# Layer-1 graph product: a third message slot, the cached product split in two from the second group on, and an earlier reload of the first streamed tile

A Trainium2 kernel in raw Bass, reviewed for correctness before it was run.

## The reference

~~~python
import numpy as np
import jax
import jax.numpy as jnp
def _softmax(x, axis=-1):
    return jax.nn.softmax(x, axis=axis)
def _gelu(x):
    return jax.nn.gelu(x, approximate=True)
def _silu(x):
    return jax.nn.silu(x)
def _sigmoid(x):
    return jax.nn.sigmoid(x)
def _layernorm(x, axis=-1, eps=1e-05):
    m = jnp.mean(x, axis=axis, keepdims=True)
    v = jnp.var(x, axis=axis, keepdims=True)
    return (x - m) / jnp.sqrt(v + eps)
def _scatter_add(tgt, idx, src, axis=0):
    return tgt.at[idx].add(src)
def _segment_sum(src, seg, n):
    return jax.ops.segment_sum(src, seg, n)
kernel_name = 'mk_adj_ffn_d2_adj_r2_410dcb'
def setup_inputs(seed: int=0):
    np.random.seed(seed)
    _w = jnp.asarray
    def _rec_inputs():
        import jax
        import jax.numpy as jnp
        _gk = jax.random.key(seed)
        x = -0.0005207 + 1.001 * jax.random.normal(jax.random.fold_in(_gk, 1), (4096, 128), jnp.float32)
        _a = jax.random.bernoulli(jax.random.fold_in(_gk, 2), 0.000976562, (4096, 4096))
        _a = jnp.logical_or(_a, jnp.swapaxes(_a, -1, -2))
        _a = jnp.logical_or(_a, jnp.eye(4096, dtype=bool))
        _af = _a.astype(jnp.float32)
        _af = _af * jax.random.uniform(jax.random.fold_in(_gk, 3), (4096, 4096), jnp.float32, 0.05, 1)
        adj = _af
        return (x, adj)
    x, adj = _rec_inputs()
    def _L0_gnn_setup():
        import jax, jax.numpy as jnp
        import numpy as np
        N = 4096
        F_IN = 128
        F_OUT = 128
        key = jax.random.key(seed)
        k_x, k_adj, k_kernel, k_bias, k_beta = jax.random.split(key, 5)
        x = jax.random.normal(k_x, (N, F_IN), dtype=jnp.float32)
        adj = jax.random.uniform(k_adj, (N, N), dtype=jnp.float32)
        limit = float(np.sqrt(6.0 / (F_IN + F_OUT)))
        kernel = jax.random.uniform(k_kernel, (F_IN, F_OUT), dtype=jnp.float32, minval=-limit, maxval=limit)
        bias = 0.01 * jax.random.normal(k_bias, (F_OUT,), dtype=jnp.float32)
        beta = 0.01 * jax.random.normal(k_beta, (N,), dtype=jnp.float32)
        return {'x': x, 'adj': adj, 'kernel': kernel, 'bias': bias, 'beta': beta}
    _L0_gnn_all = _L0_gnn_setup()
    _L0_gnn_in = {k: v for k, v in _L0_gnn_all.items() if k in ('kernel', 'bias', 'beta')}
    del _L0_gnn_all
    def _L0_ffn_setup():
        import jax, jax.numpy as jnp
        import numpy as np
        E = 8
        K = 2
        D = 128
        H = 256
        DOUT = 128
        EPS = 1e-05
        key = jax.random.key(seed)
        ks = jax.random.split(key, 9)
        s = 0.02
        return {'x': jax.random.normal(ks[0], (4, 4096, D), jnp.float32), 'gamma': 1.0 + 0.05 * jax.random.normal(ks[1], (D,), jnp.float32), 'beta': 0.05 * jax.random.normal(ks[2], (D,), jnp.float32), 'Wr': 0.01 * jax.random.normal(ks[3], (D, E), jnp.float32), 'br': jnp.zeros((E,), jnp.float32), 'W1': s * jax.random.normal(ks[4], (E, D, H), jnp.float32), 'b1': s * jax.random.normal(ks[5], (E, H), jnp.float32), 'W2': s * jax.random.normal(ks[6], (E, H, DOUT), jnp.float32), 'b2': s * jax.random.normal(ks[7], (E, DOUT), jnp.float32)}
    _L0_ffn_all = _L0_ffn_setup()
    _L0_ffn_in = {k: v for k, v in _L0_ffn_all.items() if k in ('gamma', 'beta', 'Wr', 'br', 'W1', 'b1', 'W2', 'b2')}
    del _L0_ffn_all
    def _L1_gnn_setup():
        import jax, jax.numpy as jnp
        import numpy as np
        N = 4096
        D = 128
        CUTOFF = 1.0
        MU = 1.0
        SIGMA = 0.5
        def sensitivity(r, mu, sigma):
            return jnp.exp(-(1.0 / r - 1.0 / mu) ** 2 / (2.0 * sigma * sigma))
        key = jax.random.key(seed)
        k_z, k_d, k_w = jax.random.split(key, 3)
        z = jax.random.normal(k_z, (N, D), dtype=jnp.float32)
        dist_matrix = jax.random.uniform(k_d, (N, N), dtype=jnp.float32) * 2.0 + 0.05
        W = jax.random.normal(k_w, (D, D), dtype=jnp.float32)
        B = jnp.zeros((D,), dtype=jnp.float32)
        return {'z': z, 'dist_matrix': dist_matrix, 'W': W, 'B': B}
    _L1_gnn_all = _L1_gnn_setup()
    _L1_gnn_in = {k: v for k, v in _L1_gnn_all.items() if k in ('W', 'B')}
    del _L1_gnn_all
    def _L1_ffn_setup():
        import jax, jax.numpy as jnp
        import numpy as np
        D_MODEL = 128
        EXPERT_DIM = 256
        NUM_EXPERTS = 8
        TOP_K = 2
        SEQ_LEN = 1024
        BATCH = 2
        key = jax.random.key(seed)
        ks = jax.random.split(key, 8)
        s = 0.02
        x = jax.random.normal(ks[0], (SEQ_LEN, BATCH, D_MODEL), dtype=jnp.float32)
        Wg = jax.random.normal(ks[1], (D_MODEL, NUM_EXPERTS), dtype=jnp.float32) * s
        bg = jax.random.normal(ks[2], (NUM_EXPERTS,), dtype=jnp.float32) * s
        bias = jnp.zeros((NUM_EXPERTS,), dtype=jnp.float32)
        W1 = jax.random.normal(ks[3], (NUM_EXPERTS, D_MODEL, EXPERT_DIM), dtype=jnp.float32) * s
        b1 = jax.random.normal(ks[4], (NUM_EXPERTS, EXPERT_DIM), dtype=jnp.float32) * s
        W2 = jax.random.normal(ks[5], (NUM_EXPERTS, EXPERT_DIM, D_MODEL), dtype=jnp.float32) * s
        b2 = jax.random.normal(ks[6], (NUM_EXPERTS, D_MODEL), dtype=jnp.float32) * s
        return {'x': x, 'Wg': Wg, 'bg': bg, 'bias': bias, 'W1': W1, 'b1': b1, 'W2': W2, 'b2': b2}
    _L1_ffn_all = _L1_ffn_setup()
    _L1_ffn_in = {k: v for k, v in _L1_ffn_all.items() if k in ('Wg', 'bg', 'bias', 'W1', 'b1', 'W2', 'b2')}
    del _L1_ffn_all
    return {'x': x, 'adj': adj, 'L0_gnn_kernel': _L0_gnn_in['kernel'], 'L0_gnn_bias': _L0_gnn_in['bias'], 'L0_gnn_beta': _L0_gnn_in['beta'], 'L0_ffn_gamma': _L0_ffn_in['gamma'], 'L0_ffn_beta': _L0_ffn_in['beta'], 'L0_ffn_Wr': _L0_ffn_in['Wr'], 'L0_ffn_br': _L0_ffn_in['br'], 'L0_ffn_W1': _L0_ffn_in['W1'], 'L0_ffn_b1': _L0_ffn_in['b1'], 'L0_ffn_W2': _L0_ffn_in['W2'], 'L0_ffn_b2': _L0_ffn_in['b2'], 'L1_gnn_W': _L1_gnn_in['W'], 'L1_gnn_B': _L1_gnn_in['B'], 'L1_ffn_Wg': _L1_ffn_in['Wg'], 'L1_ffn_bg': _L1_ffn_in['bg'], 'L1_ffn_bias': _L1_ffn_in['bias'], 'L1_ffn_W1': _L1_ffn_in['W1'], 'L1_ffn_b1': _L1_ffn_in['b1'], 'L1_ffn_W2': _L1_ffn_in['W2'], 'L1_ffn_b2': _L1_ffn_in['b2']}
def reference(x, adj, L0_gnn_kernel, L0_gnn_bias, L0_gnn_beta, L0_ffn_gamma, L0_ffn_beta, L0_ffn_Wr, L0_ffn_br, L0_ffn_W1, L0_ffn_b1, L0_ffn_W2, L0_ffn_b2, L1_gnn_W, L1_gnn_B, L1_ffn_Wg, L1_ffn_bg, L1_ffn_bias, L1_ffn_W1, L1_ffn_b1, L1_ffn_W2, L1_ffn_b2):
    import jax
    import jax.numpy as jnp
    def _L0_gnn_ref(x, adj, kernel, bias, beta):
        import jax, jax.numpy as jnp
        import numpy as np
        N = 4096
        F_IN = 128
        F_OUT = 128
        scale = jnp.reciprocal(jnp.sum(adj, axis=1) + beta)
        agg = adj @ x + beta[:, None] * x
        return scale[:, None] * agg @ kernel + bias
    def _L0_ffn_ref(x, gamma, beta, Wr, br, W1, b1, W2, b2):
        import jax, jax.numpy as jnp
        import numpy as np
        E = 8
        K = 2
        D = 128
        H = 256
        DOUT = 128
        EPS = 1e-05
        mu = jnp.mean(x, axis=-1, keepdims=True)
        var = jnp.mean(jnp.square(x - mu), axis=-1, keepdims=True)
        xn = (x - mu) * jax.lax.rsqrt(var + EPS) * gamma + beta
        logits = jnp.einsum('bsd,de->bse', xn, Wr) + br
        top_vals, top_idx = jax.lax.top_k(logits, K)
        w = jax.nn.softmax(top_vals, axis=-1)
        w_full = jnp.einsum('bsk,bske->bse', w, jax.nn.one_hot(top_idx, E, dtype=w.dtype))
        y = jnp.zeros(x.shape[:-1] + (DOUT,), x.dtype)
        for e in range(E):
            h = jax.nn.gelu(jnp.einsum('bsd,dh->bsh', xn, W1[e]) + b1[e], approximate=False)
            y_e = jnp.einsum('bsh,hd->bsd', h, W2[e]) + b2[e]
            y = y + y_e * w_full[..., e, None]
        return y
    def _L1_gnn_ref(z, dist_matrix, W, B):
        import jax, jax.numpy as jnp
        import numpy as np
        N = 4096
        D = 128
        CUTOFF = 1.0
        MU = 1.0
        SIGMA = 0.5
        def sensitivity(r, mu, sigma):
            return jnp.exp(-(1.0 / r - 1.0 / mu) ** 2 / (2.0 * sigma * sigma))
        msg = z @ W + B
        sens = sensitivity(dist_matrix, MU, SIGMA)
        weights = jnp.where(dist_matrix < CUTOFF, sens, 0.0)
        return weights @ msg
    def _L1_ffn_ref(x, Wg, bg, bias, W1, b1, W2, b2):
        import jax, jax.numpy as jnp
        import numpy as np
        D_MODEL = 128
        EXPERT_DIM = 256
        NUM_EXPERTS = 8
        TOP_K = 2
        SEQ_LEN = 1024
        BATCH = 2
        x_flat = x.reshape(-1, D_MODEL)
        gate_logits = x_flat @ Wg + bg + bias
        topk_vals, topk_idx = jax.lax.top_k(gate_logits, TOP_K)
        topk_w = jax.nn.softmax(topk_vals, axis=-1)
        combine = (jax.nn.one_hot(topk_idx, NUM_EXPERTS, dtype=x.dtype) * topk_w[..., None]).sum(axis=1)
        h = jax.nn.relu(jnp.einsum('td,edh->teh', x_flat, W1) + b1)
        y = jnp.einsum('teh,ehd->ted', h, W2) + b2
        out = jnp.einsum('ted,te->td', y, combine)
        return out.reshape(x.shape)
    x = x + _L0_gnn_ref(_layernorm(x, axis=-1), adj, L0_gnn_kernel, L0_gnn_bias, L0_gnn_beta)
    x = x + _L0_ffn_ref(_layernorm(x, axis=-1)[None], L0_ffn_gamma, L0_ffn_beta, L0_ffn_Wr, L0_ffn_br, L0_ffn_W1, L0_ffn_b1, L0_ffn_W2, L0_ffn_b2)[0]
    x = x + _L1_gnn_ref(_layernorm(x, axis=-1), adj, L1_gnn_W, L1_gnn_B)
    x = x + _L1_ffn_ref(_layernorm(x, axis=-1)[None], L1_ffn_Wg, L1_ffn_bg, L1_ffn_bias, L1_ffn_W1, L1_ffn_b1, L1_ffn_W2, L1_ffn_b2)[0]
    return x
_drawn_inputs = setup_inputs
def setup_inputs(seed=0):
    import zlib
    import numpy as np
    out = dict(_drawn_inputs(seed))
    spreads = {'L0_ffn_br': (0.0, 0.1), 'L1_gnn_B': (0.0, 0.412), 'L1_ffn_bias': (0.0, 0.8)}
    factors = {'L0_gnn_bias': 2.693,
     'L0_gnn_beta': 8.0,
     'L0_ffn_gamma': 8.0,
     'L0_ffn_beta': 8.0,
     'L0_ffn_Wr': 3.565,
     'L0_ffn_b1': 8.0,
     'L1_ffn_Wg': 8.0,
     'L1_ffn_bg': 22.095,
     'L1_ffn_W1': 8.0,
     'L1_ffn_b1': 41.12,
     'L1_ffn_W2': 8.0,
     'L1_ffn_b2': 64.0,
     'L0_ffn_b2': 2.728}
    for name, (base, spread) in spreads.items():
        noise = np.random.default_rng([zlib.crc32(name.encode()), seed]).standard_normal(out[name].shape)
        drawn = base * np.exp(spread * noise) if base else spread * noise
        out[name] = jnp.asarray(drawn.astype(out[name].dtype))
    for name, factor in factors.items():
        out[name] = (out[name] * factor).astype(out[name].dtype)
    return out
~~~

## The kernel before

This version passed the check below.

Parts that the change does not touch are left out, as marked.

~~~python
import concourse.bass as bass
from concourse import mybir
from contextlib import ExitStack
def gnn_moe_two_layers(nc, x_t, adj_t, kern0, bias0, beta_t, gamma, beta_ln, wr, br, w1a, b1a, w2a, b2a,
                       wm, bm, wg, bg, gate_bias, w1b, b1b, w2b, b2b, out):
    F32, F32R, U32 = mybir.dt.float32, mybir.dt.float32r, mybir.dt.uint32
    ALU, ACT = mybir.AluOpType, mybir.ActivationFunctionType
    P = 128
    N = adj_t.shape[0]
    D = kern0.shape[0]
    E = wr.shape[1]
    H = w1a.shape[1] // E
    HC = H // P
    T = N // P
    BK = 512
    NB = N // BK
    K4 = BK // P
    EPS = 1e-5
    G = 6
    NG = 5
    S1 = 3
    S2 = 5
    NF = 3
    Q = N // 4
    RV = 192
    assert D == P and T == G * NG + 2 and NB == 8 and HC == 2 and E == 8
    CUTOFF = 1.0
    TINY = 1e-18
    ctx = ExitStack()
    with ctx:
        def sb(name, shape, dt=F32):
            return ctx.enter_context(nc.sbuf_tensor(name, shape, dt))
        def sem(name):
            return ctx.enter_context(nc.semaphore(name))
        TB = N * 4
        ARENA = (nc.sbuf_base + 31) // 32 * 32
        sb("arena", [P, (1 + NG + S2 + 1) * N + 8])
        def at(name, offset, shape, dt=F32):
            return nc.alloc_sbuf_tensor_at(name, shape, dt, offset=offset)
        R_C = ARENA + TB
        R_R = R_C + NG * TB
        R_A = R_R + S2 * TB
        X = at("X", ARENA, [P, N])
# ... lines 44 to 50 left out
        C = at("C", R_C, [P, NG * N])
        R3, R4 = R_R + 3 * TB, R_R + 4 * TB
        ring = [at(f"ring{s}", o, [P, N]) for s, o in enumerate((R_R + TB, R_A, R_R + 2 * TB, R3, R4))]
        AG = at("AG", R_R, [P, N])
        MSG = at("MSG", R_R, [P, N])
# ... lines 56 to 58 left out
        PARTS = ((NF, NF + 2), (NF + 2, NB))
        BB = BK * 4
        o = R_R + 3 * TB
        NP = 4
# ... lines 63 to 68 left out
        XL = at("XL", o, [P, BK])
        XLe = at("XLe", o + BB, [P, BK])
        YS = at("YS", o + 2 * BB, [P, BK])
        AGS = at("AGS", o + 3 * BB, [P, BK])
        xT = at("xT", o + 4 * BB, [P, BK])
        xTe = at("xTe", o + 5 * BB, [P, BK])
        wT = [at(f"wT{s}", o + (6 + s) * BB, [2 * E, BK], F32R) for s in range(2)]
        WBY = E * H * 4
        W1h, W1l, W1raw, W2h, W2l, W2raw = [], [], [], [], [], []
        for L, o in ((0, R_R + TB), (1, R_C)):
            for name, hi, lo, raw, k in (("W1", W1h, W1l, W1raw, 0), ("W2", W2h, W2l, W2raw, 2)):
                hi.append(at(f"{name}h{L}", o + k * WBY, [P, E * H], F32R))
                lo.append(at(f"{name}l{L}", o + (k + 1) * WBY, [P, E * H], F32R))
                raw.append(at(f"{name}raw{L}", o + (k + 1) * WBY, [P, E * H]))
        sel = sb("sel", [2 * E, E * P], F32R)
        ident = sb("ident", [P, P])
        Kw = sb("Kw", [P, D])
        Wm = sb("Wm", [P, D])
        Bm = sb("Bm", [P, D])
        B0 = sb("B0", [P, D])
        Wrt = [sb("Wr", [P, E]), sb("Wg", [P, E])]
        brt = [sb("br_bc", [P, E]), sb("bg_bc", [P, E])]
        gb_bc = sb("gb_bc", [P, E])
        gam = sb("gam", [P, 1])
        bet = sb("bet", [P, 1])
        b1t = [sb("b1_0", [P, E * HC]), sb("b1_1", [P, E * HC])]
        b2r = [sb("b2r0", [2 * E, D]), sb("b2r1", [2 * E, D])]
        b2h = [sb("b2h0", [2 * E, D], F32R), sb("b2h1", [2 * E, D], F32R)]
        b2l = [sb("b2l0", [2 * E, D], F32R), sb("b2l1", [2 * E, D], F32R)]
        btile = sb("btile", [P, T])
        scl = sb("scl", [P, T])
        scratch = sb("scratch", [P, 1])
        scratch_a = sb("scratch_a", [P, 8])
        tiny = sb("tiny", [P, 1])
        minus2 = sb("minus2", [P, 1])
        nhalf = sb("nhalf", [P, 8])
        euler = sb("euler", [P, K4])
        iota8 = sb("iota8", [P, E])
        xs = [sb(f"xs{s}", [P, D]) for s in range(2)]
        st = sb("st", [P, 8, 6])
        ste = sb("ste", [P, K4, 6])
        mve = sb("mve", [P, K4, 2])
        vee = sb("vee", [P, K4])
        rse = sb("rse", [P, K4])
        mv = sb("mv", [P, T, 2])
        ve = sb("ve", [P, T])
        rs = sb("rs", [P, T])
        lg = sb("lg", [P, K4, E])
        mx = sb("mx", [P, K4, 8])
        ix = sb("ix", [P, K4, 8], U32)
        ixf = sb("ixf", [P, 2, K4])
        dm = sb("dm", [P, K4])
        ex = sb("ex", [P, K4])
        sm = sb("sm", [P, K4])
        wp = sb("wp", [P, 2, K4])
        oh = sb("oh", [P, 2, K4, E])
        wf = sb("wf", [P, K4, E])
        wh = sb("wh", [P, K4, E], F32R)
        wcat = sb("wcat", [P, K4, 2 * E])
        bank = ctx.enter_context(nc.psum_tensor("bank", [P, 8, BK], F32))
        MP = bank[:, 0, :]
        ME = bank[:, 1, :]
        YB = bank[:, 2, :]
        GB = bank[:, 3, :]
        HB = [bank[:, 4 + 2 * s:6 + 2 * s, :] for s in range(2)]
        x_in = [sem(f"x_in{c}") for c in range(4)]
        beta_in = sem("beta_in")
        b0_in = sem("b0_in")
        params_in = sem("params_in")
        w_in = [sem("w_in0"), sem("w_in1")]
        w_in2 = sem("w_in2")
        loaded1 = [sem(f"loaded1_{s}") for s in range(S1)]
        loaded2 = [sem(f"loaded2_{s}") for s in range(S2)]
        consts = sem("consts")
        kw_ready = sem("kw_ready")
# ... lines 144 to 204 left out
        msg_staged = sem("msg_staged")
        prod2 = sem("prod2")
        stored = sem("stored")
        def tile(t):
            return bass.ds(t * P, P)
        def blk(b):
            return bass.ds(b * BK, BK)
        M_PRE, M_END = 4, (3, 1)
        N_FIRST = 4
        ROUTE = 10
        def mp_no(L, b, k):
            return b * M_PRE + (L * NB * M_PRE + k)
        def me_no(L, b, k):
            return b * M_END[L] + (L * NB * M_END[0] + k)
        def n_no(L, b):
            return b + L * NB
        def expert_no(L, b, e):
            return b * E + (L * NB * E + e)
        def blocks(eng, body):
            body(0, 0)
# ... lines 225 to 228 left out
        def ahead_of(b, e, par, steps):
            if e + steps < E:
                return b, e + steps, par
            return None if last(b) else (b + 1, e + steps - E, 1 - par)
        def first(b):
            return isinstance(b, int) and b == 0
        def last(b):
            return isinstance(b, int) and b == NB - 1
        def arrival1(g, k):
            return (None, g * 2 + 1, g * 2 + 2, g + 1, g * 2 + 2, g * 2 + 3)[k]
        params = [(Kw[:, :], kern0), (Klast[:, :], kern0[D - 1:D, :].partition_broadcast(P)), (Wm[:, :], wm), (Bm[:, :], bm.partition_broadcast(P)),
                  (Wrt[0][:, :], wr), (Wrt[1][:, :], wg),
# ... lines 241 to 245 left out
        PARAMS = len(params)
        block = ctx.enter_context(nc.Block())
        @block.sync
        def _(sp):
            def load_x(c):
                sp.dma_start(X[:, c * 8 * P:(c + 1) * 8 * P], x_t[:, c * 8 * P:(c + 1) * 8 * P]).then_inc(x_in[c], 16)
            def load1(t, s):
                sp.wait_ge(prod1, t + 1)
                sp.dma_start(ring1[s][:, :], adj_t[tile(t), :]).then_inc(loaded1[s], 16)
            load_x(0)
            load1(0, 0)
            sp.dma_start(btile[:, :], beta_t).then_inc(beta_in, 16)
            sp.dma_start(B0[:, :], bias0.partition_broadcast(P)).then_inc(b0_in, 16)
            for c in range(1, 4):
                load_x(c)
            def group_loads1(g):
                sp.dma_start(C[:, bass.ds(g * N, N)], adj_t[tile(g * G + 1), :]).then_inc(loaded_c, 16)
                for k in range(1, G):
                    load1(g * G + (1 + k), (1 + k) % S1)
                    if first(g) and k == 2:
                        for dst, src in params:
                            sp.dma_start(dst, src).then_inc(params_in, 16)
            group_loads1(0)
            with sp.Fori(1, NG) as g:
                sp.wait_ge(prod1, g * G + (1 + 1))
                group_loads1(g)
            load1(T - 1, (T - 1) % S1)
            sp.dma_start(W1raw[0][:, :], w1a).then_inc(w_in[0], 16)
            sp.dma_start(W2raw[0][:, :], w2a).then_inc(w_in2, 16)
            def load2(t, s):
                sp.dma_start(ring[s][:, :], adj_t[tile(t), :]).then_inc(loaded2[s], 16)
            sp.wait_ge(hid_ready, HC * E * NB)
            load2(2, 0)
            sp.wait_ge(w2_done, NP + E * NB)
            load2(3, 1)
            load2(4, 2)
            load2(5, 3)
            sp.wait_ge(me_free, NB * M_END[0])
            load2(6, 4)
            with sp.Fori(1, NG) as g:
                for k in range(1, G):
                    sp.wait_ge(prod2, g * G + (k - G + 3))
                    load2(g * G + (1 + k), k - 1)
            sp.dma_start(W1raw[1][:, :], w1b).then_inc(w_in[1], 16)
            sp.dma_start(W2raw[1][:, :], w2b).then_inc(w_in[1], 16)
            for s, t in ((0, 0), (1, T - 1)):
                sp.wait_ge(prod2, (NG - 1) * G + (s + 1) + 3)
                load2(t, s)
            def store(b):
                sp.wait_ge(me_free, me_no(1, b, 0) + 1)
                sp.dma_start(out[:, blk(b)], X[:, blk(b)]).then_inc(stored, 16)
            with sp.Fori(0, NB - 1) as b:
                store(b)
            store(NB - 1)
            sp.wait_ge(stored, 16 * NB)
        @block.gpsimd
        def _(pool):
            pool.memset(ident[:, :], 0.0).then_inc(consts, 1)
            pool.memset(seed[:, :], 0.0).then_inc(consts, 1)
            for s in range(2):
                pool.memset(xs[s][:, D - 1:D], 1.0).then_inc(consts, 1)
            pool.memset(tiny[:, :], TINY).then_inc(consts, 1)
            pool.memset(minus2[:, :], -2.0).then_inc(consts, 1)
            pool.memset(nhalf[:, :], -0.5).then_inc(consts, 1)
            pool.memset(euler[:, :], 2.718281828459045).then_inc(consts, 1)
            pool.iota(iota8[:, :], [[1, E]], base=0, channel_multiplier=0,
                      allow_small_or_imprecise_dtypes=True).then_inc(consts, 1)
            pool.wait_ge(consts, 9)
            pool.affine_select(out=ident[:, :], in_=ident[:, :], compare_op=ALU.not_equal, fill=1.0, base=0,
                               pattern=[[-1, P]], channel_multiplier=1).then_inc(consts, 1)
            v = seed[:, :].rearrange("p (e q) -> p e q", q=P)
            for r in range(2):
                if r:
                    pool.wait_ge(consts, 11)
                pool.affine_select(out=v, in_=v, compare_op=ALU.not_equal, fill=1.0, base=-E * r,
                                   pattern=[[-1, E], [0, P]], channel_multiplier=1).then_inc(consts, 1)
            def first_powers(c):
                pool.wait_ge(var_ready, c + 1)
# ... lines 324 to 330 left out
            def stationary(t, s):
                pool.wait_ge(xs_f, t + 1)
                pool.wait_ge(prod1, t + 2)
                pool.tensor_tensor(X[:, tile(t)], X[:, tile(t)], B0[:, :], ALU.add).then_inc(biased, 1)
                pool.tensor_copy(xsh[s][:, :], xs[s][:, :]).then_inc(xs_h, 1)
                pool.wait_ge(xs_h, t + 1)
                pool.tensor_tensor(xsl[s][:, :], xs[s][:, :], xsh[s][:, :].bitcast(F32), ALU.subtract).then_inc(xs_ready, 1)
            first_powers(0)
            pool.wait_ge(b0_in, 16)
# ... lines 340 to 368 left out
            def experts(L):
# ... lines 370 to 375 left out
                pool.wait_ge(evac_a[L], 3)
                pool.wait_ge(evac_v[L], 4)
                pool.wait_ge(mp_ready, mp_no(L, 0, 0) + 1)
                stage(L, 1)
                for e in range(2):
                    low_hidden(L, 0, e)
                def body(b, par):
                    for e in range(E):
                        if e == 0 and not last(b):
                            power(n_no(L, b + 1))
                        if e == 3 and not last(b):
                            gate_exp(L, b + 1)
                        nxt = ahead_of(b, e, par, 2)
                        if nxt:
                            low_hidden(L, *nxt[:2])
                        if e == 1 and L == 0 and not first(b):
                            end(b - 1)
                        if e == 5 and not last(b) and not (isinstance(b, int) and b == NB - 2):
                            pool.wait_ge(mp_ready, mp_no(L, b + 1, 0) + 1)
                            stage(L, b + 2)
                body(0, 0)
                with pool.Fori(0, (NB - 4) // 2) as g:
                    body(g * 2 + 1, 1)
                    body(g * 2 + 2, 0)
                body(NB - 3, 1)
                body(NB - 2, 0)
                body(NB - 1, 1)
                if L == 0:
                    end(NB - 1)
            experts(0)
            def message(k, t, s):
                pool.wait_ge(prod2, k + 1)
                pool.tensor_copy(xs[s][:, :], MSG[:, tile(t)]).then_inc(msg_staged, 1)
            pool.wait_ge(me_free, NB * M_END[0])
            with pool.Fori(0, NG) as g:
                for k in range(G):
                    message(g * G + k, g * G + (1 + k), k % 2)
            message(T - 2, 0, 0)
            message(T - 1, T - 1, 1)
            pool.wait_ge(w_in[1], 32)
            pool.tensor_copy(W1h[1][:, :], W1raw[1][:, :]).then_inc(split1, 1)
            split_low(1, W1h[1], W1l[1], W1raw[1], split1)
            experts(1)
        @block.vector
        def _(dve):
            def settle():
                nc.vector.memset(scratch[:, :], 0.0)
            def norm_stats(n, src, factor, eps):
                settle()
                for k in range(K4):
                    ins = nc.vector.bn_stats(st[:, k, :], src(k))
                ins.then_inc(stats_done, 1)
                dve.wait_ge(stats_done, n + (N_FIRST + 1))
                settle()
                for k in range(K4):
                    ins = nc.vector.bn_aggr(mv[:, k, :], st[:, k, :])
                ins.then_inc(aggr_done, 1)
                dve.wait_ge(aggr_done, n + (N_FIRST + 1))
                nc.vector.tensor_scalar(ve[:, 0:K4], mv[:, 0:K4, 1], factor, eps, ALU.mult, ALU.add).then_inc(var_ready, 1)
            def normalise(n, src):
                dve.wait_ge(rstd_ready, n + (N_FIRST + 1))
                for k in range(K4):
                    ins = nc.vector.tensor_scalar(XL[:, k * P:(k + 1) * P], src(k), mv[:, k, 0:1], rs[:, k:k + 1],
                                                  ALU.subtract, ALU.mult)
                ins.then_inc(normed, 1)
            def end_stats(b):
                settle()
                for k in range(K4):
                    ins = nc.vector.bn_stats(ste[:, k, :], X[:, tile(b * K4 + k)])
                ins.then_inc(e_stats, 1)
                dve.wait_ge(e_stats, b + 1)
                settle()
                for k in range(K4):
# ... lines 449 to 458 left out
            def X_rows(b):
                return lambda k: X[:, tile(b * K4 + k)]
            dve.sem_inc(gated, 2)
            def evacuate(L, banks):
                for b in banks:
                    dve.wait_ge(bank_done[L], b + 1)
                    nc.vector.tensor_copy(AG[:, b * BK:(b + 1) * BK], bank[:, b, :]).then_inc(evac_v[L], 1)
# ... lines 466 to 494 left out
            def prepare(t, s, xslot, arrivals, cached=None):
                if cached is None:
                    dve.wait_ge(loaded1[s], arrivals * 16)
                    block = ring1[s][:, tile(t)]
                else:
                    dve.wait_ge(loaded_c, cached * 16 + 16)
                    block = C[:, bass.ds(cached * N + t * P, P)]
                    nc.vector.tensor_copy(saved[:, :], block).then_inc(c_saved, 1)
                dve.wait_ge(prod1, t + 2)
                nc.vector.tensor_scalar(xs[xslot][:, 0:D - 1], X[:, bass.ds(t * P, D - 1)], mv[:, bass.ds(t, 1), 0],
                                        rs[:, bass.ds(t, 1)], ALU.subtract, ALU.mult).then_inc(xs_f, 1)
                if cached is not None:
                    dve.wait_ge(c_saved, cached + 1)
                nc.vector.scalar_tensor_tensor(block, ident[:, :], btile[:, bass.ds(t, 1)],
                                               block, ALU.mult, ALU.add).then_inc(tile_ready, 1)
            def low_tile(t, s, part, cached=None):
                c = slice(PARTS[part][0] * BK, PARTS[part][1] * BK)
                h = slice(c.start - NF * BK, c.stop - NF * BK)
                src = ring1[s][:, c] if cached is None else C[:, bass.ds(cached * N + c.start, c.stop - c.start)]
                dve.wait_ge(hi1_ready, t * 2 + (part + 1))
                nc.vector.tensor_tensor(lo1[s][:, c], src, hi1[:, h].bitcast(F32), ALU.subtract).then_inc(lo1_ready, 1)
# ... lines 516 to 534 left out
            def group(g):
                for k in range(G):
                    t = 1 + k
                    cached = g if k == 0 else None
                    low_tile(g * G + t, t % S1, 0, cached)
                    low_tile(g * G + t, t % S1, 1, cached)
# ... lines 541 to 545 left out
                    elif isinstance(g, int) and g == NG - 1:
                        prepare(T - 1, (T - 1) % S1, (T - 1) % 2, NG + 1)
                    else:
                        prepare(g * G + (t + 1), (t + 1) % S1, (t + 1) % 2, None, g + 1)
                    cached_piece(g, k, 1)
# ... lines 551 to 572 left out
            def add_graph(L, b):
                u = mp_no(L, b, 0)
                dve.wait_ge(mp_ready, u + 1)
                if L == 0:
                    for k in range(K4):
                        t = b * K4 + k
                        ins = nc.vector.scalar_tensor_tensor(X[:, tile(t)], MP[:, k * P:(k + 1) * P],
                                                             scl[:, bass.ds(t, 1)], X[:, tile(t)], ALU.mult, ALU.add)
                else:
                    ins = nc.vector.tensor_tensor(X[:, blk(b)], MP, X[:, blk(b)], ALU.add)
                ins.then_inc(mp_free, 1)
                dve.wait_ge(mp_free, u + 1)
                if L == 0:
                    norm_stats(n_no(L, b), X_rows(b), 1.0 + EPS, EPS * EPS)
                else:
                    norm_stats(n_no(L, b), X_rows(b), 1.0, EPS)
            def low_part(L, b, par):
# ... lines 590 to 647 left out
            def experts(L):
# ... lines 649 to 662 left out
                def body(b, par):
                    ahead, behind = not last(b), not first(b)
                    for e in range(E):
                        if e == 0 and ahead:
# ... lines 667 to 692 left out
            def mask(u, s, arrivals):
                dve.wait_ge(loaded2[s], arrivals * 16)
                nc.vector.scalar_tensor_tensor(ring[s][:, :], ring[s][:, :], CUTOFF, ring[s][:, :],
                                               ALU.is_lt, ALU.mult).then_inc(masked, 1)
                v = ring[s][:, 0:RV]
                dve.wait_ge(masked, u + 1)
                nc.vector.tensor_scalar(v, v, TINY, None, ALU.add).then_inc(v_tiny, 1)
# ... lines 700 to 702 left out
            def square_streamed(u, s):
                dve.wait_ge(inverse, u + 1)
                dve.wait_ge(v_inverse, u + 1)
                nc.vector.scalar_tensor_tensor(ring[s][:, :], ring[s][:, :], 2.0, ring[s][:, :],
                                               ALU.subtract, ALU.mult).then_inc(square, 1)
            def stream(g):
# ... lines 709 to 723 left out
        def _(act):
# ... lines 725 to 729 left out
            def high_tile(t, s, cached=None):
                act.wait_ge(tile_ready, t + 1)
                for part, (b0, b1) in enumerate(PARTS):
                    if part == 0:
                        act.wait_ge(prod_a, t + 1)
                    else:
                        act.wait_ge(prod1, t + S1)
                    n = (b1 - b0) * BK
# ... lines 738 to 758 left out
            def group(g):
                for k in range(G):
                    high_tile(g * G + (1 + k), (1 + k) % S1, g if k == 0 else None)
                    if k == 0 and not first(g):
                        cached_exp(g - 1, 1)
                    if k == 2:
# ... lines 765 to 791 left out
            def hidden(L, b, e):
                n = expert_no(L, b, e)
                act.wait_ge(w2_done, n + 1)
                for c in range(HC):
                    act.wait_ge(hid_ready, n * 2 + (c + 1))
                    nc.scalar.activation(hid[e % NP][:, c, :], HB[e % 2][:, c, :], ACT.Gelu if L == 0 else ACT.Relu,
                                         bias=b1t[L][:, e * HC + c:e * HC + c + 1]).then_inc(acted, 1)
            def high_hidden(L, b, e):
# ... lines 800 to 803 left out
            def transposed_rows(L, b, par):
                u = mp_no(L, b, 1)
                act.wait_ge(mp_ready, u + 1)
                if L == 0:
                    nc.scalar.activation(xT[:, :], MP, ACT.Identity, scale=gam[:, :], bias=bet[:, :]).then_inc(mp_free, 1)
                else:
                    nc.scalar.activation(xT[:, :], MP, ACT.Copy).then_inc(mp_free, 1)
                act.wait_ge(mp_free, u + 1)
# ... lines 812 to 818 left out
            def invert_first(u, s):
                act.wait_ge(masked, u + 1)
                nc.scalar.activation(ring[s][:, RV:N], ring[s][:, RV:N], ACT.Ln, bias=tiny[:, :]).then_inc(logged, 1)
            def invert_second(u, s):
                act.wait_ge(logged, u + 1)
                nc.scalar.activation(ring[s][:, RV:N], ring[s][:, RV:N], ACT.Exp, scale=-1.0).then_inc(inverse, 1)
            def experts(L):
                transposed_rows(L, 0, 0)
# ... lines 827 to 832 left out
                def body(b, par):
                    ahead, behind = not last(b), not first(b)
                    for e in range(E):
                        nxt = ahead_of(b, e, par, 3)
# ... lines 837 to 856 left out
            def sensitivity(u, s):
                act.wait_ge(square, u + 1)
                nc.scalar.activation(ring[s][:, :], ring[s][:, :], ACT.Exp, scale=-2.0,
                                     bias=minus2[:, :]).then_inc(f_ready, 1)
            def stream(g):
                for s in range(S2):
                    if not (first(g) and s == 0):
                        invert_second(g * S2 + s, s)
                    invert_first(g * S2 + (s + 1), (s + 1) % S2)
                    if not (first(g) and s == 0):
                        sensitivity(g * S2 + (s - 1), (s - 1) % S2)
            stream(0)
# ... lines 869 to 879 left out
        def _(pe):
            pe.sem_inc(prod1, S1)
            pe.sem_inc(prod_a, 1)
            pe.sem_inc(w2_done, NP)
            pe.sem_inc(prod2, 2)
            def graph_rows(L, b):
                pe.wait_ge(staged, b + (NB * L + 1))
                if not (first(b) and L == 0):
                    pe.wait_ge(mp_free, mp_no(L, b, 0))
                for k in range(K4):
                    a = AGS[:, k * P:(k + 1) * P]
                    if L == 0:
                        ins = nc.tensor.matmul(MP[:, k * P:(k + 1) * P], a, Kw[:, :], start=True, stop=True)
                    else:
                        ins = nc.tensor.transpose(MP[:, k * P:(k + 1) * P], a, ident[:, :])
                ins.then_inc(mp_ready, 1)
            def product(xslot, adj, start, stop):
                for b in range(NB):
                    ins = nc.tensor.matmul(bank[:, b, :], xs[xslot][:, :], adj[:, b * BK:(b + 1) * BK],
                                           start=start, stop=stop)
                    if stop:
                        ins.then_inc(bank_done[1], 1)
                        if b == 3:
                            early_rows(1)
                return ins
            def early_rows(L):
                if L == 0:
# ... lines 907 to 909 left out
                if L == 0:
                    for k in range(K4):
                        ins = nc.tensor.transpose(ME[:, k * P:(k + 1) * P], AGS[:, k * P:(k + 1) * P], ident[:, :])
                    ins.then_inc(sums_ready, 1)
            def graph1(t, s, x, start=False, stop=False, cached=None):
                pe.wait_ge(tile_ready, t + 1)
                for b in range(NF):
                    src = (ring1[s][:, b * BK:(b + 1) * BK] if cached is None
                           else C[:, bass.ds(cached * N + b * BK, BK)])
                    ins = nc.tensor.matmul(bank[:, b, :], xs[x][:, :], src, start=start, stop=stop)
                    if stop:
                        ins.then_inc(bank_done[0], 1)
                pe.wait_ge(xs_ready, t + 1)
                for part, (b0, b1) in enumerate(PARTS):
                    pe.wait_ge(lo1_ready, t * 2 + (part + 1))
                    for b in range(b0, b1):
                        h = hi1[:, (b - NF) * BK:(b - NF + 1) * BK]
                        nc.tensor.matmul(bank[:, b, :], xsh[x][:, :], h, start=start, stop=False)
                        nc.tensor.matmul(bank[:, b, :], xsl[x][:, :], h, start=False, stop=False)
                        ins = nc.tensor.matmul(bank[:, b, :], xsh[x][:, :], lo1[s][:, b * BK:(b + 1) * BK],
                                               start=False, stop=stop)
                        if stop:
                            ins.then_inc(bank_done[0], 1)
                    if stop and part == 0:
                        early_rows(0)
                    if not stop:
                        ins.then_inc(prod_a if part == 0 else prod1, 1)
            graph1(0, 0, 0, start=True)
            with pe.Fori(0, NG) as g:
                for k in range(G):
                    t = 1 + k
                    graph1(g * G + t, t % S1, t % 2, cached=g if k == 0 else None)
            graph1(T - 1, (T - 1) % S1, (T - 1) % 2, stop=True)
            def row_sums():
# ... lines 944 to 966 left out
            def transpose_output(L, b):
                pe.wait_ge(y_out, b + (NB * L + 1))
                if not (first(b) and L == 0):
                    pe.wait_ge(me_free, me_no(L, b, 0))
                for k in range(K4):
# ... lines 972 to 985 left out
            def up(L, b, e, par):
# ... lines 987 to 990 left out
                for c in range(HC):
                    pe.wait_ge(acted, n * 2 + (c + 1))
                    w = slice((e * HC + c) * P, (e * HC + c + 1) * P)
                    nc.tensor.matmul(HB[s][:, c, :], W1h[L][:, w], XTh[par][:, :], start=True, stop=False)
                    nc.tensor.matmul(HB[s][:, c, :], W1h[L][:, w], XTl[par][:, :], start=False, stop=False)
                    nc.tensor.matmul(HB[s][:, c, :], W1l[L][:, w], XTh[par][:, :], start=False,
                                     stop=True).then_inc(hid_ready, 1)
            def gate(L, b, e, par):
# ... lines 999 to 1003 left out
            def output_bias(L, b, par):
                if not (first(b) and L == 0):
                    pe.wait_ge(y_out, b + NB * L)
                nc.tensor.matmul(YB, b2h[L][:, :], wT[par][:, :], start=True, stop=False)
                nc.tensor.matmul(YB, b2l[L][:, :], wT[par][:, :], start=False, stop=False)
            def down(L, b, e):
                n = expert_no(L, b, e)
                pe.wait_ge(hi_ready, n + 1)
                for c in range(HC):
                    w = slice((e * HC + c) * D, (e * HC + c + 1) * D)
                    nc.tensor.matmul(YB, W2h[L][:, w], hhi[e % 2][:, c, :], start=False, stop=False)
                    nc.tensor.matmul(YB, W2l[L][:, w], hhi[e % 2][:, c, :], start=False, stop=False)
                for c in range(HC):
                    pe.wait_ge(lo_ready, n * 2 + (c + 1))
                    w = slice((e * HC + c) * D, (e * HC + c + 1) * D)
                    ins = nc.tensor.matmul(YB, W2h[L][:, w], hlo[e % NP][:, c, :],
                                           start=False, stop=(e == E - 1 and c == HC - 1))
                ins.then_inc(w2_done, 1)
            def experts(L):
# ... lines 1023 to 1037 left out
                pe.wait_ge(split2, 3 * L + 3)
                def body(b, par):
                    ahead, behind = not last(b), not first(b)
                    for e in range(E):
                        if e == 0 and ahead:
                            graph_rows(L, b + 1)
                        nxt = ahead_of(b, e, par, 3)
                        if nxt:
                            up(L, *nxt)
                        nxt = ahead_of(b, e, par, 2)
                        if nxt:
                            gate(L, *nxt)
                        if e == 0:
                            output_bias(L, b, par)
                        if e == 5 and ahead:
                            transpose_gates(L, b + 1)
                        down(L, b, e)
                        if e == 1 and behind:
                            transpose_output(L, b - 1)
                        if e == 1 and ahead:
                            transpose_rows(L, b + 1)
                        if e == 2 and ahead:
                            logits(L, b + 1)
                        if e == 4 and behind and L == 0:
                            transpose_messages(b - 1)
                        if e == 6 and behind and L == 0:
                            messages(b - 1)
                blocks(pe, body)
                transpose_output(L, NB - 1)
                if L == 0:
                    transpose_messages(NB - 1)
                    messages(NB - 1)
            experts(0)
            pe.wait_ge(me_free, NB * M_END[0])
            pe.wait_ge(y_out, NB)
            pe.wait_ge(c_ready, 2 * NG)
            def graph2_cached(g, start=False):
                pe.wait_ge(msg_staged, g * G + 1)
                for b in range(NB):
                    ins = nc.tensor.matmul(bank[:, b, :], xs[0][:, :], C[:, bass.ds(g * N + b * BK, BK)],
                                           start=start, stop=False)
                ins.then_inc(prod2, 1)
            def graph2_streamed(k, u, s, stop=False):
                pe.wait_ge(msg_staged, k + 1)
                pe.wait_ge(f_ready, u + 1)
                product(1 - s % 2, ring[s], False, stop).then_inc(prod2, 1)
            def group(g, start=False):
                graph2_cached(g, start)
                for s in range(S2):
                    graph2_streamed(g * G + (1 + s), g * S2 + s, s)
            group(0, start=True)
            with pe.Fori(1, NG) as g:
                group(g)
            for s in range(2):
                pe.wait_ge(msg_staged, T - 1 + s)
                pe.wait_ge(f_ready, NG * S2 + s + 1)
                ins = product(s, ring[s], False, s == 1)
                if s == 0:
                    ins.then_inc(prod2, 1)
            experts(1)
def kernel(x, adj, L0_gnn_kernel, L0_gnn_bias, L0_gnn_beta, L0_ffn_gamma, L0_ffn_beta, L0_ffn_Wr, L0_ffn_br,
           L0_ffn_W1, L0_ffn_b1, L0_ffn_W2, L0_ffn_b2, L1_gnn_W, L1_gnn_B, L1_ffn_Wg, L1_ffn_bg, L1_ffn_bias,
           L1_ffn_W1, L1_ffn_b1, L1_ffn_W2, L1_ffn_b2):
    import numpy as np
    import concourse.bacc as bacc
    from concourse import mybir as mb
    from concourse.bass_utils import run_bass_kernel_spmd
    N, D = np.shape(x)
    P = 128
    def rows(a):
        return np.asarray(a).reshape(N // P, P, D).transpose(1, 0, 2).reshape(P, -1)
    def up(w):
        return np.asarray(w).transpose(1, 0, 2).reshape(D, -1)
    def chunks(w):
        w = np.asarray(w)
        return w.reshape(w.shape[0], w.shape[1] // P, P, -1).transpose(2, 0, 1, 3).reshape(P, -1)
    ins = {
        "x_t": rows(x), "adj_t": np.asarray(adj).T, "kern0": L0_gnn_kernel, "bias0": L0_gnn_bias,
        "beta_t": np.asarray(L0_gnn_beta).reshape(N // P, P).T,
        "gamma": np.asarray(L0_ffn_gamma).reshape(D, 1), "beta_ln": np.asarray(L0_ffn_beta).reshape(D, 1),
        "wr": L0_ffn_Wr, "br": L0_ffn_br, "w1a": up(L0_ffn_W1), "b1a": chunks(L0_ffn_b1),
        "w2a": chunks(L0_ffn_W2), "b2a": L0_ffn_b2, "wm": L1_gnn_W, "bm": L1_gnn_B,
        "wg": L1_ffn_Wg, "bg": L1_ffn_bg, "gate_bias": L1_ffn_bias, "w1b": up(L1_ffn_W1),
        "b1b": chunks(L1_ffn_b1), "w2b": chunks(L1_ffn_W2), "b2b": L1_ffn_b2,
    }
    nc = bacc.Bacc("TRN2", target_bir_lowering=False, num_devices=1)
    arrays, args = {}, []
    for name, a in ins.items():
        a = np.ascontiguousarray(a)
        arrays[f"in_{name}"] = a
        args.append(nc.dram_tensor(f"in_{name}", a.shape, mb.dt.from_np(a.dtype), kind="ExternalInput").ap())
    args.append(nc.dram_tensor("out_x", (P, N), mb.dt.float32, kind="ExternalOutput").ap())
    gnn_moe_two_layers(nc, *args)
    r = run_bass_kernel_spmd(nc, [arrays], core_ids=[0])
    got = r.results[0]["out_x"]
    return got.reshape(P, N // P, D).transpose(1, 0, 2).reshape(N, D)
~~~

## The change

In the second layer's graph product, each group of six adjacency tiles has one cached tile in `C` and five streamed through `ring`. From the second group on, the change splits the cached product into two four-bank halves and runs the first streamed product between them. That frees ring slot 0 one half-product sooner, so its reload waits for one count less on `prod2`. A third `xs` slot keeps the cached message alive until its second half has been multiplied.

~~~diff
--- before.py
+++ after.py
@@ -103,9 +103,9 @@
         minus2 = sb("minus2", [P, 1])
         nhalf = sb("nhalf", [P, 8])
         euler = sb("euler", [P, K4])
         iota8 = sb("iota8", [P, E])
-        xs = [sb(f"xs{s}", [P, D]) for s in range(2)]
+        xs = [sb(f"xs{s}", [P, D]) for s in range(3)]
         st = sb("st", [P, 8, 6])
         ste = sb("ste", [P, K4, 6])
         mve = sb("mve", [P, K4, 2])
         vee = sb("vee", [P, K4])
@@ -283,9 +283,9 @@
             sp.wait_ge(me_free, NB * M_END[0])
             load2(6, 4)
             with sp.Fori(1, NG) as g:
                 for k in range(1, G):
-                    sp.wait_ge(prod2, g * G + (k - G + 3))
+                    sp.wait_ge(prod2, g * G + (k - G + (2 if k == 1 else 3)))
                     load2(g * G + (1 + k), k - 1)
             sp.dma_start(W1raw[1][:, :], w1b).then_inc(w_in[1], 16)
             sp.dma_start(W2raw[1][:, :], w2b).then_inc(w_in[1], 16)
             for s, t in ((0, 0), (1, T - 1)):
@@ -408,9 +408,9 @@
                 pool.tensor_copy(xs[s][:, :], MSG[:, tile(t)]).then_inc(msg_staged, 1)
             pool.wait_ge(me_free, NB * M_END[0])
             with pool.Fori(0, NG) as g:
                 for k in range(G):
-                    message(g * G + k, g * G + (1 + k), k % 2)
+                    message(g * G + k, g * G + (1 + k), k % 3)
             message(T - 2, 0, 0)
             message(T - 1, T - 1, 1)
             pool.wait_ge(w_in[1], 32)
             pool.tensor_copy(W1h[1][:, :], W1raw[1][:, :]).then_inc(split1, 1)
@@ -1070,22 +1070,26 @@
             experts(0)
             pe.wait_ge(me_free, NB * M_END[0])
             pe.wait_ge(y_out, NB)
             pe.wait_ge(c_ready, 2 * NG)
-            def graph2_cached(g, start=False):
+            def graph2_cached(g, banks, start=False):
                 pe.wait_ge(msg_staged, g * G + 1)
-                for b in range(NB):
+                for b in banks:
                     ins = nc.tensor.matmul(bank[:, b, :], xs[0][:, :], C[:, bass.ds(g * N + b * BK, BK)],
                                            start=start, stop=False)
-                ins.then_inc(prod2, 1)
-            def graph2_streamed(k, u, s, stop=False):
+                return ins
+            def graph2_streamed(k, u, s):
                 pe.wait_ge(msg_staged, k + 1)
                 pe.wait_ge(f_ready, u + 1)
-                product(1 - s % 2, ring[s], False, stop).then_inc(prod2, 1)
+                product((1 + s) % 3, ring[s], False, False).then_inc(prod2, 1)
             def group(g, start=False):
-                graph2_cached(g, start)
+                ins = graph2_cached(g, range(NB if start else NB // 2), start)
+                if start:
+                    ins.then_inc(prod2, 1)
                 for s in range(S2):
                     graph2_streamed(g * G + (1 + s), g * S2 + s, s)
+                    if s == 0 and not start:
+                        graph2_cached(g, range(NB // 2, NB)).then_inc(prod2, 1)
             group(0, start=True)
             with pe.Fori(1, NG) as g:
                 group(g)
             for s in range(2):
~~~

## The check

The check is the build for the chip, then a run in the instruction-level simulator with its race detector on. The run must end, and the outputs must be finite and agree with the reference within bounds. The ways it can end:

A. it passes
B. a data race: two accesses to the same memory (SBUF, PSUM or DRAM) that nothing orders, a PSUM bank conflict among them
C. a semaphore race: a wait that different increments can meet, or an increment or clear that is not ordered with a wait and can change what the wait sees
D. deadlock or hang: instructions wait on each other for ever, whether the build finds the cycle, the simulator stops, or the run times out
E. NaN or inf turns up in an output or on the way
F. wrong values: finite, but they differ from the reference by more than the check allows
G. a read of memory that was never written or still holds another tile's data, or an access out of bounds
H. the build refuses the kernel: no space, an operand or instruction that the hardware rules do not allow, or a check of the builder such as low-precision accumulation
I. the chip stops the program with an error

## The review, before the run

The count everything hangs on is `prod2`. It starts at 2 through `pe.sem_inc(prod2, 2)`, so its value is 2 plus the increments so far. In groups 1 to 4 the order is cached banks 0–3, streamed `s == 0` (increment), cached banks 4–7 (increment), then `s` = 1..4 (one increment each). In group 0, `start` is true. All eight cached banks run first with `if start: ins.then_inc(prod2, 1)`, and streamed `s == 0` increments second.

**`xs` slots (Pool writes, PE reads).** Message j waits `prod2 >= j+1`, meaning j−1 increments, and goes to slot `k % 3`. PE reads slot 0 for the cached tile and `(1 + s) % 3` for streamed tiles, which match.
- The tight case is k=3 into slot 0. It waits for 6g+2 increments, and the cached second half is increment 6g+2. Safe.
- k=4 into slot 1 waits for 6g+3, and its last reader finished at 6g+1 (6g+2 in group 0). Safe.
- k=5 into slot 2 waits for 6g+4, and its reader finished at 6g+3. Safe.
- The next group's k=0 waits for 6g+5, and k=3 finished at 6g+4. Safe.
- The tail messages 30 and 31 use slots 0 and 1, last read at increments 28 and 29. They wait for 29 and 30. Safe.

**Progress.** Streamed `s == 0` needs message 6g+1, which needs 6g increments, all from earlier groups. `s == 1` needs message 6g+2, which needs 6g+1. There is no cycle. Each group still adds six increments.

**PSUM.** Banks 0–7 are opened once, by group 0 with `start=True`. Later halves accumulate without start, and order within a bank does not matter beyond rounding.

**`C` and the weights.** `W1raw[1]` and `W2raw[1]` lie over the second halves of `C` slots 0 and 1. Their loads follow the last loop wait, `prod2 >= 26`, when groups 0–3 are finished. Safe.

**Ring reload (SP DMA writes; DVE, ACT and PE use).** For k ≥ 2 the wait is 6g+k−3, which is the value after product k of group g−1. That is right for every g.

For k = 1 the wait is now `g*G + (k - G + 2)`, or 6g−3:
- g=2: 9, so 7 increments. Group 1's first increment is its streamed `s == 0`. Right.
- g=3 and g=4: 15 and 21, right by the same count.
- g=1: 3, so one increment. The previous group is group 0, whose first increment is the *cached* product. Streamed `s == 0` raises `prod2` to 4, the value the old wait required.

On the first trip of `with sp.Fori(1, NG) as g`, SP may therefore issue `load2(8, 0)` into `ring[0]` as soon as the cached product of group 0 ends. PE has then still to run `product((1 + s) % 3, ring[s], False, False)` on tile 2 in that buffer.

Nothing else holds SP. Its earlier waits are on `prod1`, `hid_ready`, `w2_done` and `me_free`, all from layer 0. PE's waits on `msg_staged` and `f_ready` order PE after Pool and ACT, and do not order the DMA after PE.

The overlap is also real in time. The Trainium skill ("DMA: Bandwidth & Descriptors") puts the fixed cost of a DMA near 2 µs, and this one moves 2 MiB. The PE reads of `ring[0]` are eight fp32 matmuls 512 columns wide, just starting. Both touch the whole tile. If unreported, later banks would multiply raw tile 8 by tile 2's message.

**The tail.** Loads of tiles 0 and 31 wait for 28 and 29, after group 4's `s` = 0 and 1. Safe.

**Space.** The third `xs` slot adds 512 bytes per partition. Listed allocations come to about 211 kB against the roughly 208 KiB usable in the skill's SBUF page, so it appears to fit, though some lines are not shown.

**Least trust:** the k = 1 wait at g = 1, which assumes the interleaved order that group 0 does not use.

A 3%, B 90%, C 1%, D 1%, E 0.5%, F 2%, G 1%, H 1%, I 0.5%

Forecast: B.

## The result

The version failed with a data race.

~~~text
RaceCondition: Single-core race (core 0)
WRITE(ring0_57) without proper synchronization with prior op WRITE(ring0_57) which is Activation instruction #378, but this WRITE is only synchronized with Activation instructions through #374. The current op is SDMA packets on HWDGE queue of SP (qSPDynamicHW) engines 0,1,2,3,4,5,6,7,8,9,10,11,12,13,14,15 (#62 on engine 0).
Prior Instruction I-3911 : ACT Activation wait:S[square]>=1 out=[dt.float32@ring0_57_set:[[4096, 128], [1, 4096]]] in=[dt.float32@ring0_57_set:[[4096, 128], [1, 4096]], dt.float32@minus2_set:[[1, 128], [1, 1]], -2, 0] func=ActivationFunctionType.Exp  update:S[f_ready]++1
Current Instruction I-251 :  SP DMACopy out=[dt.float32@ring0_57_set:[[4096, 128], [1, 4096]], R64[SP_bcreg0_lo:SP_bcreg0_hi]] in=[dt.float32@in_adj_t_set:R[SP_tmp_249][[4096, 128], [1, 4096]], R64[SP_bcreg0_lo:SP_bcreg0_hi]] queue=qSPDynamicHW mode=Copy oob_is_err=True cce_op=AluOpType.bypass single_packet=False ant_dge_precooked=True  update:S[loaded2_0]+=16
~~~

## The repair

A later version passed the same check. Against the failing version:

~~~diff
--- before.py
+++ after.py
@@ -1071,28 +1071,26 @@
             pe.wait_ge(me_free, NB * M_END[0])
             pe.wait_ge(y_out, NB)
             pe.wait_ge(c_ready, 2 * NG)
             def graph2_cached(g, banks, start=False):
                 pe.wait_ge(msg_staged, g * G + 1)
                 for b in banks:
                     ins = nc.tensor.matmul(bank[:, b, :], xs[0][:, :], C[:, bass.ds(g * N + b * BK, BK)],
                                            start=start, stop=False)
                 return ins
-            def graph2_streamed(k, u, s):
+            def graph2_streamed(k, u, s, count=1):
                 pe.wait_ge(msg_staged, k + 1)
                 pe.wait_ge(f_ready, u + 1)
-                product((1 + s) % 3, ring[s], False, False).then_inc(prod2, 1)
+                product((1 + s) % 3, ring[s], False, False).then_inc(prod2, count)
             def group(g, start=False):
-                ins = graph2_cached(g, range(NB if start else NB // 2), start)
-                if start:
-                    ins.then_inc(prod2, 1)
+                graph2_cached(g, range(NB if start else NB // 2), start)
                 for s in range(S2):
-                    graph2_streamed(g * G + (1 + s), g * S2 + s, s)
+                    graph2_streamed(g * G + (1 + s), g * S2 + s, s, 2 if start and s == 0 else 1)
                     if s == 0 and not start:
                         graph2_cached(g, range(NB // 2, NB)).then_inc(prod2, 1)
             group(0, start=True)
             with pe.Fori(1, NG) as g:
                 group(g)
             for s in range(2):
                 pe.wait_ge(msg_staged, T - 1 + s)
                 pe.wait_ge(f_ready, NG * S2 + s + 1)
                 ins = product(s, ring[s], False, s == 1)
~~~

## Why

**The fault.** Two lines disagree about group 0. SP's reload wait became `sp.wait_ge(prod2, g * G + (k - G + (2 if k == 1 else 3)))`. For k = 1 this assumes that the first increment of the previous group belongs to the streamed product out of `ring[0]`. PE builds groups 1 to 4 that way. Group 0 still runs all eight cached banks first and counts them at once with `if start:` / `ins.then_inc(prod2, 1)`.

**The arithmetic.** `pe.sem_inc(prod2, 2)` puts the semaphore at 2. On SP's first trip, g = 1 and k = 1, the wait is for 6 + (1 − 6 + 2) = 3. Group 0's cached product raises `prod2` from 2 to 3, so SP may issue `load2(8, 0)`. The old wait was for 4, reached only by `graph2_streamed(1, 0, 0)`. That call executes `pe.wait_ge(f_ready, u + 1)` before it reads `ring[0]`, so a value of 4 proved that ACT's work on the slot was finished. A value of 3 comes from group 0's cached product, which does not wait on `f_ready`.

**How the message arises.** The prior instruction waits for `S[square]>=1`, takes `minus2` as bias and updates `f_ready`. This is `sensitivity(u, s)` with `u + 1` equal to 1, so u = 0 and s = 0: the in-place `ACT.Exp` on the first streamed tile. The later write is an SP DMA into `ring0_57` that updates `loaded2_0`. Its source address comes from a register, which fits the load inside the loop.

The trip is g = 1. At g = 2 the wait is for 9, hence after seven increments, and the product of u = 0 is among them. The checker finds the DMA ordered behind ACT only through #374, while the Exp is #378. It reports write against write. PE's read of the same tile, which follows that Exp through `f_ready`, is unordered with the DMA as well.

**The repair.** Group 0's cached product no longer increments. Its streamed product at s = 0 increments by two, through `2 if start and s == 0 else 1` and `.then_inc(prod2, count)`. Now `prod2` goes from 2 to 4 in one step, and SP's wait for 3 can pass only after that product. The chain ACT Exp, `f_ready`, PE product, `prod2`, SP DMA is closed again. This is a cure: a real dependency orders the two writes, and PE's read too.

Both halves are needed. Dropping the cached increment alone would leave group 0 one short. Keeping it beside the count of two would make group 0 give seven. With both edits each group still gives six, so the later thresholds keep their meaning.

Message k = 2 of group 0 waits for 3 and is now held until the streamed product has ended. That is no deadlock: of Pool's messages the product needs k = 0 and k = 1, whose waits for 1 and 2 are met by the initial count.

The new `count=1` parameter only carries the number. The repair leaves alone the three `xs` slots, the split of the cached product in groups 1 to 4 and SP's `2 if k == 1`; that the repaired version passes shows the check does not object to them.

A wait of 4 on SP's first trip alone would restore the same order from the other side; not run.

**Not settled.** Which wait covers ACT as far as #374, and which bytes would be lost in an actual run.

## On a chip

Harm is to be expected on a chip: in the code nothing holds the DMA behind ACT's Exp or PE's read, so tile 8 can land over tile 2's weights, or the Exp can rewrite freshly loaded data, and the sums would then be wrong. The Trainium skill's architecture overview calls unsynchronised concurrent access to the same memory a real hazard; no chip run is shown, so how often it would strike is open.

## The review in hindsight

The forecast was right. The deciding step was to work the k = 1 wait out separately for g = 1: "The previous group is group 0, whose first increment is the *cached* product." Checking only g = 2 to 4 would have shown a consistent pattern.

There is one gap. The review named PE's read in `product((1 + s) % 3, ring[s], False, False)` as the access overrun, and the tool named an earlier one, ACT's in-place Exp on the same slot. The review mentioned that `f_ready` orders PE after ACT, but did not go on: if `prod2` at 3 does not cover the streamed product, it does not cover the `f_ready` wait in front of it either. So ACT's `sensitivity(0, 0)` was unordered with the DMA too.

The cited fixed cost of about 2 µs adds little: the same page puts most of it in completion latency, not before the first byte.

## What to carry to other kernels

When a wait on a counting semaphore is lowered because the producer's order changed, write down which instruction makes each increment, separately for the peeled first group and for the loop. The first trip of the consumer's loop may wait on the peeled group, as here, and a special case such as `start` there can give the same number another meaning. When a threshold turns out too low, list every engine whose work on the buffer was ordered only through the missed increment, writers before the last reader included.
